# A change to a kernel

A Trainium2 kernel in raw Bass. Each change is traced through the code before it is run; then its result is given, and at the end why.

## The inputs

From the reference program:

~~~python
kernel_name = 'mk_seq_preln_d1_jaxref_r4_2fe606'
~~~

The reference program's inputs, by name, type and shape:

~~~text
L0_attn_hidden_states: float32 [1, 4096, 1024]
L0_attn_in_proj_w: float32 [1024, 4096]
L0_attn_conv_w: float32 [2048, 4]
L0_attn_conv_b: float32 [2048]
L0_attn_x_proj_w: float32 [96, 2048]
L0_attn_dt_proj_w: float32 [2048, 64]
L0_attn_dt_bias: float32 [2048]
L0_attn_A_log: float32 [2048, 16]
L0_attn_D_param: float32 [2048]
L0_attn_out_proj_w: float32 [1024, 2048]
L0_attn_dt_ln_w: float32 [64]
L0_attn_B_ln_w: float32 [16]
L0_attn_C_ln_w: float32 [16]
L0_ffn_q_scales: float32 [1024, 32]
L0_ffn_q_vals: int32 [1024, 32, 32]
L0_ffn_bias: float32 [1024]
~~~

## The kernel

This version passes the check below. Parts that the changes do not touch are left out, as marked.

~~~python
from contextlib import ExitStack
import concourse.bass as bass
from concourse import mybir
ALU = mybir.AluOpType
ACT = mybir.ActivationFunctionType
AX = mybir.AxisListType
F32 = mybir.dt.float32
I32 = mybir.dt.int32
ds = bass.ds
P = 128
L, H, DIN, N, R, KC = 4096, 1024, 2048, 16, 64, 4
QB = 32
G0, G1, SPARE = range(3)
T = 256
NC = L // T
TT = T // P
KH = H // P
PAIRS = DIN // (2 * P)
TILES = DIN // P
E = R + 2 * N
NQ = 4
GW = NQ * T
HALF = GW // 2
EPS_LN = 1e-5
EPS_RMS = 1e-6
ZERO_POINT = 128.0
class Stages:
    def __init__(self, c, looped=False):
        self.c = c
        self.parity = c % 2
        self.looped = looped
        self.scan = looped or 0 <= c < NC
        self.inproj = looped or 0 <= c + 1 < NC
        self.outproj = looped or 0 <= c - 1 < NC
        self.ffn = looped or 0 <= c - 2 < NC
        self.norm1 = looped or 0 <= c + 2 < NC
    def x_job(self, last):
        return self.looped or 0 <= self.c + (2 if last else 1) < NC
    def next_scan(self, last):
        return self.inproj if last else self.scan
    def jobs(self, bank, j):
        last = j == PAIRS - 1
# ... lines 43 to 58 left out
    def steps(self):
        return range(PAIRS - 1 if self.c == -2 else 0, PAIRS)
def after(n):
    return max(n, 0) + 1 if isinstance(n, int) else n + 1
def landed(n):
    return 16 * after(n)
LOOP = range(2, NC - 2)
def bank_uses(st, c, bank, j, job=None):
    def uses(i):
        one = Stages(i)
        return sum(len(one.jobs(bank, k)) for k in one.steps())
# ... lines 70 to 78 left out
def iterations(eng, body):
    for c in range(-2, LOOP[0]):
        body(Stages(c), c)
    with eng.Fori(LOOP[0] // 2, (LOOP[-1] + 1) // 2) as two:
        for parity in range(2):
            body(Stages(LOOP[0] + parity, looped=True), 2 * two + parity)
    for c in range(LOOP[-1] + 1, NC + 2):
        body(Stages(c), c)
def steps(eng, c, step):
    if isinstance(c, int) and c == -2:
        step(PAIRS - 1)
        return
    step(0)
    with eng.Fori(1, PAIRS - 2) as j:
        step(j)
    step(PAIRS - 2)
    step(PAIRS - 1)
def build_program(nc, x, win, wout, wf_codes, wf_scales, ffn_bias, xproj, dtw_in, convw_in, convb_in,
                  dtb_in, alog_in, dparam_in, lnw_in, out):
    ctx = ExitStack()
    with ctx:
        def sb(name, shape, dt=F32):
            return ctx.enter_context(nc.sbuf_tensor(name, shape, dt))
        def pb(name, shape):
            return ctx.enter_context(nc.psum_tensor(name, shape, F32))
        sems = []
        def sem(name):
            sems.append(ctx.enter_context(nc.semaphore(name)))
            return sems[-1]
        dma_sems = []
        def dsem(name):
            dma_sems.append(ctx.enter_context(nc.semaphore(name)))
            return dma_sems[-1]
        xc_dram = nc.dram_tensor("xc_scratch", (NC * PAIRS, P, 2 * T), F32, kind="Internal").ap()
        wf_dram = nc.dram_tensor("wf_scratch", (KH, P, KH * P), F32, kind="Internal").ap()
        bc_dram = nc.dram_tensor("bc_scratch", (NC, 2 * N, T), F32, kind="Internal").ap()
# ... lines 115 to 130 left out
        hstate = sb("hstate", [P, TILES * N])
# ... lines 132 to 165 left out
        hps = pb("hps", [P, GW])
# ... lines 167 to 186 left out
        conv, mx_dve, xc_ready, scans, hcs = (sem("conv"), sem("mx_dve"), sem("xc_ready"), sem("scans"),
                                                       sem("hcs"))
# ... lines 189 to 202 left out
            def _(sp):
                for s in sems:
                    sp.sem_inc(s, 1)
                for s in dma_sems:
                    sp.sem_inc(s, 16)
# ... lines 208 to 215 left out
        def _(sp):
# ... lines 217 to 224 left out
            def iteration(st, c):
                if st.scan and not st.inproj:
                    sp.wait_ge(xc_st, landed(NC * PAIRS))
                if st.outproj:
                    sp.wait_ge(out_st, landed(c - 2))
                    sp.dma_start(x2[:, 1 - st.parity, :].rearrange("p (t h) -> p t h", t=TT),
                                 x_rows[c - 1]).then_inc(xres_in, 16)
                def step(j):
                    S = c * PAIRS + j
# ... lines 234 to 257 left out
                    def next_z():
                        if nx.next_scan(nx_last):
                            sp.wait_ge(dt_mm, after(S + 2))
                            sp.dma_start(dtw[:], dtw_in[j_x]).then_inc(dtw_in_s, 16)
                            sp.wait_ge(z_mm, after(S + 2))
                            sp.dma_start(wz[:].rearrange("p a b -> p (a b)"), win[j_x + PAIRS]).then_inc(wz_in, 16)
                    def next_f():
                        if nx.ffn:
                            sp.wait_ge(wf_st, landed(KH))
                            sp.wait_ge(f_mm, after(S - 2 * PAIRS + 1))
                            sp.dma_start(wf[:].rearrange("p a b -> p (a b)"), wf_dram[jn]).then_inc(wf_in, 16)
                    def next_b(q):
                        if st.scan:
                            sp.wait_ge(dbxs, after(8 * S + NQ + q + 1))
                        sp.dma_start(bb[:, NQ * q:NQ * (q + 1), :].rearrange("p n t -> p (n t)"),
                                     bc_dram[c + 1, NQ * q:NQ * (q + 1), :].rearrange("n t -> (n t)")
                                     .partition_broadcast(P)).then_inc(bb_in[q], 16)
                    def next_c(q):
                        if st.scan:
                            sp.wait_ge(hcs, after(16 * S + 2 * (NQ + q) + 2))
                        sp.dma_start(cb[:, NQ * q:NQ * (q + 1), :].rearrange("p n t -> p (n t)"),
                                     bc_dram[c + 1, N + NQ * q:N + NQ * (q + 1), :].rearrange("n t -> (n t)")
                                     .partition_broadcast(P)).then_inc(cb_in[q], 16)
                    if last and st.inproj:
                        sp.wait_ge(ss_evac, after(c + 2))
                        sp.dma_start(bc_dram[c + 1], ssmT[R:E, :]).then_inc(bc_st, 16)
# ... lines 284 to 288 left out
                    next_z()
                    if last and st.inproj:
                        next_b(2)
                        next_c(2)
                        next_b(3)
                    next_f()
                    if last and st.inproj:
                        next_c(3)
                    if first and st.norm1:
                        sp.wait_ge(l1_tr, after(4 * (c + 2)))
                        sp.wait_ge(l2_tr, after(4 * (c - 1)))
                        sp.dma_start(xrow[:], x_rows[c + 2]).then_inc(xrow_in, 16)
                    if last and st.ffn:
                        sp.wait_ge(g1_free, after(bank_uses(st, c + 1, G1, 0)))
                        sp.dma_start(out_rows[c - 2], x2[:, st.parity, :].rearrange("p (t h) -> p t h", t=TT)
                                     ).then_inc(out_st, 16)
                steps(sp, c, step)
            iterations(sp, iteration)
            sp.wait_ge(out_st, landed(NC))
        @block.gpsimd
        def _(pool):
            nc.gpsimd.memset(ident[:], 0.0).then_inc(id_zero, 1)
            nc.gpsimd.memset(eps_ln[:], EPS_LN).then_inc(zeroed, 1)
            nc.gpsimd.memset(eps_rms[:], EPS_RMS).then_inc(zeroed, 1)
            nc.gpsimd.memset(hstate[:], 0.0).then_inc(zeroed, 1)
            nc.gpsimd.memset(xhist[:], 0.0).then_inc(zeroed, 1)
            nc.gpsimd.memset(ssm[:], 0.0).then_inc(zeroed, 1)
            pool.wait_ge(id_zero, after(1))
            nc.gpsimd.affine_select(out=ident[:], in_=ident[:], compare_op=ALU.not_equal, fill=1.0, base=0,
                                    pattern=[[-1, P]], channel_multiplier=1).then_inc(id_ready, 1)
            def group_of_b(S, k, chunk):
                a, q = divmod(k, NQ)
                pool.wait_ge(scans, after(16 * S + 2 * (k - 1)))
                pool.wait_ge(bb_in[q], landed(chunk + 1))
                if k == 0:
                    pool.wait_ge(dtx_ready, after(S + 1))
                nc.gpsimd.tensor_tensor(
                    dbx[:, k % 2, :].rearrange("p (n t) -> p n t", n=NQ),
                    dtx[:, a * T:(a + 1) * T].unsqueeze(1).to_broadcast([P, NQ, T]),
                    bb[:, NQ * q:NQ * (q + 1), :], ALU.mult).then_inc(dbxs, 1)
            def group_sum(S, k):
                pool.wait_ge(hcs, after(16 * S + 2 * k + 2))
                pool.wait_ge(sum_mm, after(8 * S + k - 3))
                nc.gpsimd.tensor_tensor(half[:, k % 4, :], hc[:, k % 2, 0:HALF], hc[:, k % 2, HALF:GW],
                                        ALU.add).then_inc(halves, 1)
            def iteration(st, c):
                def step(j):
                    S = c * PAIRS + j
                    first, pre, last = (isinstance(j, int) and j == n for n in (0, PAIRS - 2, PAIRS - 1))
                    zz = st.next_scan(last)
                    def add_bias(tt):
                        if first and st.ffn:
                            pool.wait_ge(l2_ready, after(c - 1))
                            pool.wait_ge(consts_in, landed(8))
                            rows = x2[:, st.parity, tt * H:(tt + 1) * H]
                            nc.gpsimd.tensor_tensor(rows, rows, biasb[:], ALU.add).then_inc(bias_add, 1)
                    if st.scan:
                        for k in range(1, 7):
                            group_of_b(S, k, c)
                            group_sum(S, k - 1)
                            if k >= 5:
                                add_bias(k - 5)
                        group_of_b(S, 7, c)
                    elif st.ffn:
                        add_bias(0)
                        add_bias(1)
                    if zz:
                        pool.wait_ge(dt_ready, after(S + 2))
                        pool.wait_ge(xc_in, landed(S + 2))
                        pool.wait_ge(dbxs, after(8 * (S + 1)))
                        nc.gpsimd.tensor_tensor(dtx[:], dt[:, (j + 1) % 2, :], xcs[:, (j + 1) % 2, :],
                                                ALU.mult).then_inc(dtx_ready, 1)
                        group_of_b(S + 1, 0, c + 1 if last else c)
                    if st.scan:
                        group_sum(S, 6)
                        group_sum(S, 7)
                if st.scan:
                    steps(pool, c, step)
                elif st.inproj:
                    step(PAIRS - 1)
                elif st.ffn:
                    step(0)
            iterations(pool, iteration)
        @block.tensor
        def _(pe):
            def transposes(src, tt, i, g, done):
                for m in range(4):
                    kk = 4 * (i % 2) + m
                    mm = nc.tensor.transpose(g[:, m * P:(m + 1) * P], src[:, tt, kk * P:(kk + 1) * P], ident[:])
                mm.then_inc(done, 1)
            pe.wait_ge(id_ready, after(1))
            pe.wait_ge(l1_ready, after(1))
            for i in range(4):
                if i >= 2:
                    pe.wait_ge((spare_free, g0_free)[i % 2], after(1))
                transposes(xrow, i // 2, i, (spare1, g0)[i % 2], l1_tr)
            def iteration(st, c):
                def step(j):
                    S = c * PAIRS + j
                    first, pre, last = (isinstance(j, int) and j == n for n in (0, PAIRS - 2, PAIRS - 1))
                    zz = st.next_scan(last)
                    def earlier(bank, job):
                        return after(bank_uses(st, c, bank, j, job))
                    spare = ysum[:, ds((j + 1) % 2 * 2 * T, 2 * T)]
                    scanned = Stages(c - 1).scan if first and isinstance(c, int) else st.scan
                    def group_sum(SG, j_sum, k):
                        a, q = divmod(k, NQ)
                        pe.wait_ge(halves, after(8 * SG + k + 1))
                        for i in range(2):
                            mm = nc.tensor.matmul(ysum[:, ds(j_sum % 2 * 2 * T + a * T, T)], ident[:],
                                                  half[:, k % 4, i * T:(i + 1) * T],
                                                  start=(q == 0 and i == 0), stop=(q == NQ - 1 and i == 1))
                        mm.then_inc(sum_mm, 1)
                    def group(k):
                        if not st.scan:
                            return
                        if k == 0:
                            pe.wait_ge(spare_free, earlier(SPARE, None))
                            pe.wait_ge(y_ready, after(S - 1))
                        group_sum(S, j, k)
                    def in_proj(w, parity, done):
                        for a in range(2):
                            for kk in range(KH):
                                mm = nc.tensor.matmul(g0[:, a * T:(a + 1) * T], w[:, kk, a * P:(a + 1) * P],
                                                      xnT[:, parity, kk, :], start=(kk == 0), stop=(kk == KH - 1))
                        mm.then_inc(done, 1)
                    def dt_proj():
                        pe.wait_ge(dtw_in_s, landed(S + 2))
                        pe.wait_ge(ss_evac, after(c + 2 if last else c + 1))
                        pe.wait_ge(y_dve, after(S))
                        pe.wait_ge(spare_free, earlier(SPARE, "dt"))
                        for a in range(2):
                            mm = nc.tensor.matmul(spare[:, a * T:(a + 1) * T], dtw[:, a * P:(a + 1) * P],
                                                  ssmT[0:R, :], start=True, stop=True)
                        mm.then_inc(dt_mm, 1)
                    def out_proj(part):
                        if not st.outproj:
                            return
                        if part == 0:
                            pe.wait_ge(wo_in, landed(S - PAIRS + 1))
                            pe.wait_ge(y_ready, after(c * PAIRS - 1))
                            pe.wait_ge(g1_free, earlier(G1, "o"))
                        if part == 3:
                            pe.wait_ge(y_ready, after(c * PAIRS))
                        for kt in range(part * TILES // 4, (part + 1) * TILES // 4):
                            mm = nc.tensor.matmul(g1[:, 0:T], wo[:, kt, :],
                                                  ybuf[:, (1 - st.parity) * PAIRS + kt // 2,
                                                       (kt % 2) * T:(kt % 2 + 1) * T],
                                                  start=(kt == 0), stop=(kt == TILES - 1))
                        if part == 3:
                            mm.then_inc(o_mm, 1)
                    def ffn(tt):
                        if not st.ffn:
                            return
                        if tt == 0:
                            pe.wait_ge(wf_in, landed(S - 2 * PAIRS + 1))
                            pe.wait_ge(l2_evac, after(4 * (c - 1)))
                            pe.wait_ge(g1_free, earlier(G1, "f"))
                        for kk in range(KH):
                            mm = nc.tensor.matmul(g1[:, tt * P:(tt + 1) * P], x2nT[:, kk, tt * P:(tt + 1) * P],
                                                  wf[:, kk, :], start=(kk == 0), stop=(kk == KH - 1))
                        if tt == TT - 1:
                            mm.then_inc(f_mm, 1)
                    def norm2(i):
                        if not (first and st.ffn):
                            return
                        if i == 0:
                            pe.wait_ge(l2_ready, after(c - 1))
                            pe.wait_ge(y_dve, after(min(S, NC * PAIRS) if isinstance(S, int) else S))
                        pe.wait_ge((spare_free, g0_free)[i % 2], earlier((SPARE, G0)[i % 2], f"l2t{i}"))
                        transposes(xrow, i // 2, i, (spare, g0)[i % 2], l2_tr)
                    def norm1(i):
                        if not (pre and st.norm1):
                            return
                        if i == 0:
                            pe.wait_ge(l1_ready, after(c + 3))
                            pe.wait_ge(y_dve, after(S))
                        pe.wait_ge((spare_free, g0_free)[i % 2], earlier((SPARE, G0)[i % 2], f"l1t{i}"))
                        transposes(xrow, i // 2, i, (spare, g0)[i % 2], l1_tr)
                    if st.x_job(last):
                        pe.wait_ge(wx_in, landed(S + PAIRS + 2))
                        pe.wait_ge(l1_evac, after(4 * (c + 3 if last else c + 2)))
                        pe.wait_ge(g0_free, earlier(G0, "x"))
                        in_proj(wx, st.parity if last else 1 - st.parity, x_mm)
                    if scanned and not (first and isinstance(c, int) and c == 0):
                        group_sum(S - 1, j + 1, 6)
                        group_sum(S - 1, j + 1, 7)
                    if st.inproj:
                        pe.wait_ge(g1_free, earlier(G1, "xp"))
                        pe.wait_ge(xc_ready, after(S + PAIRS + 1))
                        for tt in range(TT):
                            for a in range(2):
                                mm = nc.tensor.matmul(g1[:, tt * E:(tt + 1) * E],
                                                      xcn[:, a * T + tt * P:a * T + (tt + 1) * P],
                                                      xprojw[:, 2 * j + a, :], start=(a == 0), stop=(a == 1))
                        mm.then_inc(xp_mm, 1)
                    group(0)
                    out_proj(0)
                    out_proj(1)
                    group(1)
                    if zz and not first and not last:
                        dt_proj()
                    norm2(0)
                    out_proj(2)
                    norm2(1)
                    if last and st.inproj:
                        pe.wait_ge(rms_ready, after(c + 2))
                        pe.wait_ge(g0_free, earlier(G0, "nt"))
                        for tt in range(TT):
                            mm = nc.tensor.transpose(g0[0:E, tt * P:(tt + 1) * P], ssn[:, tt, :], ident[:])
                        mm.then_inc(ss_tr, 1)
                    out_proj(3)
                    norm2(2)
                    group(2)
                    norm2(3)
                    if zz and last:
                        dt_proj()
                    if zz:
                        pe.wait_ge(wz_in, landed(S + 2))
                        pe.wait_ge(g0_free, earlier(G0, "z"))
                        in_proj(wz, 1 - st.parity if last else st.parity, z_mm)
                    group(3)
                    if zz and first:
                        dt_proj()
                    if st.outproj:
                        pe.wait_ge(o_evac, after(S - PAIRS + 1))
                        pe.wait_ge(g1_free, earlier(G1, "ot"))
                        for tt in range(TT):
                            mm = nc.tensor.transpose(g1[:, tt * P:(tt + 1) * P], ostage[:, tt * P:(tt + 1) * P],
                                                     ident[:])
                        mm.then_inc(o_tr, 1)
                    group(4)
                    ffn(0)
                    group(5)
                    norm1(0)
                    ffn(1)
                    norm1(1)
                    norm1(2)
# ... lines 527 to 530 left out
        def _(act):
# ... lines 532 to 535 left out
            def rstd(mv, r, stats, ln, ready, n):
                act.wait_ge(stats, after(n))
                nc.scalar.activation(r[:], mv[:, :, 1], ACT.Ln, bias=eps_ln[:]).then_inc(ln, 1)
                act.wait_ge(ln, after(n))
                nc.scalar.activation(r[:], r[:], ACT.Exp, scale=-0.5).then_inc(ready, 1)
            def norm_evac(dst, n, i, spare, tr, evac):
                act.wait_ge(tr, after(n + i + 1))
                src = spare if i % 2 == 0 else g0[:]
                nc.scalar.copy(dst[:, 4 * (i % 2):4 * (i % 2) + 4, (i // 2) * P:(i // 2 + 1) * P],
                               src.rearrange("p (k t) -> p k t", k=4)).then_inc(evac, 1)
                act.wait_ge(evac, after(n + i + 1))
                act.sem_inc((spare_free, g0_free)[i % 2], 1)
            rstd(mv1, rstd1, l1_stats, l1_ln, l1_r, 1)
            for i in range(4):
                norm_evac(xnT[:, 0], 0, i, spare1, l1_tr, l1_evac)
            def iteration(st, c):
                def step(j):
                    S = c * PAIRS + j
                    first, pre, last = (isinstance(j, int) and j == n for n in (0, PAIRS - 2, PAIRS - 1))
                    SX = S + PAIRS + 1
                    SN = S + 1
                    zz = st.next_scan(last)
                    jn = 0 if last else j + 1
                    def group(k):
                        if not st.scan:
                            return
                        a, q = divmod(k, NQ)
                        if k == 0:
                            act.wait_ge(dt_ready, after(S + 1))
                            act.wait_ge(a_ready, after(1))
                        for b in range(2):
                            act.wait_ge(scans, after(16 * S + 2 * k + b - 1))
                            for i in range(2):
                                n = NQ * q + 2 * b + i
                                at = (2 * b + i) * T
                                ins = nc.scalar.activation(dA[:, at:at + T], dt[:, j % 2, a * T:(a + 1) * T], ACT.Exp,
                                                           scale=a_neg[:, ds((2 * j + a) * N + n, 1)])
                            ins.then_inc(exps, 1)
                    def x_taps():
                        act.wait_ge(x_mm, after(SX + 1))
                        act.wait_ge(conv, after(6 * SX))
                        nc.scalar.copy(xpre[:, :, 0:KC - 1], xhist[:, ds(2 * jn, 2), :]).then_inc(hist_read, 1)
                        act.wait_ge(hist_read, after(SX + 1))
                        g = g0[:].rearrange("p (a t) -> p a t", a=2)
                        nc.scalar.copy(xpre[:, :, KC - 1:], g)
                        nc.scalar.copy(xhist[:, ds(2 * jn, 2), :], g[:, :, T - KC + 1:T]).then_inc(x_evac, 1)
                        act.wait_ge(x_evac, after(SX + 1))
                        act.sem_inc(g0_free, 1)
                        act.wait_ge(xp_mm, after(SX))
                        act.wait_ge(xc_st, landed(SX))
                        for a in range(2):
                            ins = nc.scalar.activation(xcn[:, a * T:(a + 1) * T], xpre[:, a, 0:T], ACT.Identity,
                                                       bias=convb[:, ds(2 * jn + a, 1)],
                                                       scale=convw[:, ds((2 * jn + a) * KC, 1)])
                        ins.then_inc(tap0, 1)
                    def x_sigmoid():
                        act.wait_ge(conv, after(6 * SX + 6))
                        act.wait_ge(xc_ready, after(SX))
                        nc.scalar.activation(ux[:], xcn[:], ACT.Abs).then_inc(ux_act, 1)
                        act.wait_ge(ux_act, after(3 * SX + 1))
                        nc.scalar.activation(ux[:], ux[:], ACT.Exp, scale=-1.0).then_inc(ux_act, 1)
                        act.wait_ge(ux_act, after(3 * SX + 2))
                        nc.scalar.activation(ux[:], ux[:], ACT.Ln, bias=1.0).then_inc(ux_act, 1)
                    def dt_softplus():
                        act.wait_ge(dt_mm, after(SN + 1))
                        act.wait_ge(dt_ready, after(SN))
                        act.wait_ge(dtx_ready, after(SN - 1))
                        for a in range(2):
                            b = dtb[:, ds(2 * jn + a, 1)]
                            g = ysum[:, ds((j + 1) % 2 * 2 * T + a * T, T)]
                            nc.scalar.activation(ud[:, a * T:(a + 1) * T], g, ACT.Abs, bias=b)
                            ins = nc.scalar.activation(dt[:, (j + 1) % 2, a * T:(a + 1) * T], g, ACT.Relu, bias=b)
# ... lines 608 to 616 left out
                    def z_out():
                        act.wait_ge(z_mm, after(SN + 1))
                        act.wait_ge(y_ready, after(SN - 1))
                        nc.scalar.copy(gate[:, (j + 1) % 2, :], g0[:]).then_inc(z_evac, 1)
                        act.wait_ge(z_evac, after(SN + 1))
                        act.sem_inc(g0_free, 1)
                    def z_sigmoid():
                        act.wait_ge(z_evac, after(SN + 1))
                        act.wait_ge(dt_ready, after(SN + 1))
                        act.sem_inc(z_go, 1)
                        nc.scalar.activation(uz[:], gate[:, (j + 1) % 2, :], ACT.Abs).then_inc(uz_act, 1)
                        act.wait_ge(uz_act, after(3 * SN + 1))
                        nc.scalar.activation(uz[:], uz[:], ACT.Exp, scale=-1.0).then_inc(uz_act, 1)
                        act.wait_ge(uz_act, after(3 * SN + 2))
                        nc.scalar.activation(uz[:], uz[:], ACT.Ln, bias=1.0).then_inc(uz_act, 1)
                    def norm1(i):
                        if pre and st.norm1:
                            if i == 0:
                                act.wait_ge(z_mm, after((c + 1) * PAIRS))
                            norm_evac(xnT[:, st.parity], 4 * (c + 2), i, spare1, l1_tr, l1_evac)
                    def norm2(i):
                        if first and st.ffn:
                            if i == 0:
                                act.wait_ge(f_mm, after(PAIRS * (c - 2)))
                            norm_evac(x2nT, 4 * (c - 2), i, spare1, l2_tr, l2_evac)
                    group(0)
                    if st.inproj:
                        act.wait_ge(xc_ready, after(SX))
                        act.dma_start(xc_dram[S + PAIRS], xcn[:]).then_inc(xc_st, 16)
                    group(1)
                    if st.scan:
                        act.wait_ge(mz_dve, after(S + 1))
                        nc.scalar.activation(uz[:], uz[:], ACT.Exp).then_inc(sz_act, 1)
                    if first and st.ffn:
                        rstd(mv2, rstd2, l2_stats, l2_ln, l2_r, c - 1)
                    group(2)
                    if last and st.inproj:
                        act.wait_ge(rms_dve, after(3 * (c + 1) + 3))
                        nc.scalar.activation(ssq[:, 0:2], ssq[:, 0:2], ACT.Ln, bias=eps_rms[:], scale=1.0 / R)
# ... lines 656 to 678 left out
                    if st.outproj:
                        act.wait_ge(o_mm, after(S - PAIRS + 1))
                        act.wait_ge(o_tr, after(S - PAIRS))
                        nc.scalar.copy(ostage[:], g1[:, 0:T]).then_inc(o_evac, 1)
                        act.wait_ge(o_evac, after(S - PAIRS + 1))
                        act.sem_inc(g1_free, 1)
# ... lines 685 to 688 left out
                    group(5)
                    if zz and first:
                        dt_softplus()
                    group(6)
                    if zz:
                        z_out()
                        if not first:
                            z_sigmoid()
                    if st.x_job(last):
                        act.wait_ge(mx_dve, after(SX + 1))
                        nc.scalar.activation(ux[:], ux[:], ACT.Exp).then_inc(sx_act, 1)
                    group(7)
                    if zz and first:
                        z_sigmoid()
                    for i in range(4):
                        norm1(i)
                steps(act, c, step)
            iterations(act, iteration)
        @block.vector
        def _(dve):
            def stats(rows, bst, mv, mid, done, n):
                for tt in range(TT):
                    for h in range(2):
                        ins = nc.vector.bn_stats(bst[:, tt, 6 * h:6 * h + 6], rows(tt, h))
                ins.then_inc(mid, 1)
                dve.wait_ge(mid, after(n))
                dve.sem_inc(aggr_go, 1)
                for tt in range(TT):
                    ins = nc.vector.bn_aggr(mv[:, tt, :], bst[:, tt, :])
                ins.then_inc(done, 1)
            def norm1_stats(chunk):
                dve.wait_ge(xrow_in, landed(chunk + 1))
                stats(lambda tt, h: xrow[:, tt, h * 512:(h + 1) * 512], bst1, mv1, l1_dve, l1_stats, chunk + 1)
            def norm1_apply(chunk):
                dve.wait_ge(l1_r, after(chunk + 1))
                for tt in range(TT):
                    ins = nc.vector.tensor_scalar(xrow[:, tt, :], xrow[:, tt, :], mv1[:, tt, 0:1], rstd1[:, tt:tt + 1],
                                                  ALU.subtract, ALU.mult)
                ins.then_inc(l1_ready, 1)
            dve.wait_ge(a_exp, after(1))
            nc.vector.tensor_scalar(a_neg[:], a_neg[:], -1.0, None, ALU.mult).then_inc(a_ready, 1)
            norm1_stats(0)
            norm1_apply(0)
            dve.wait_ge(zeroed, after(5))
            def iteration(st, c):
                def step(j):
                    S = c * PAIRS + j
                    first, pre, last = (isinstance(j, int) and j == n for n in (0, PAIRS - 2, PAIRS - 1))
                    SX = S + PAIRS + 1
                    SN = S + 1
                    zz = st.next_scan(last)
                    jn = 0 if last else j + 1
                    def group(k):
                        if not st.scan:
                            return
                        a, q = divmod(k, NQ)
                        dve.wait_ge(dbxs, after(8 * S + k + 1))
                        for b in range(2):
                            dve.wait_ge(hcs, after(16 * S + 2 * k + b - 1))
                            dve.wait_ge(exps, after(16 * S + 2 * k + b + 1))
                            for m in (2 * b, 2 * b + 1):
                                ins = nc.vector.tensor_tensor_scan(
                                    hps[:, m * T:(m + 1) * T], dA[:, m * T:(m + 1) * T],
                                    dbx[:, k % 2, m * T:(m + 1) * T],
                                    hstate[:, ds((2 * j + a) * N + NQ * q + m, 1)], ALU.mult, ALU.add)
                            ins.then_inc(scans, 1)
                        dve.wait_ge(cb_in[q], landed(c + 1))
                        dve.wait_ge(halves, after(8 * S + k - 1))
                        for b in range(2):
                            dve.wait_ge(scans, after(16 * S + 2 * k + b + 1))
                            nc.vector.tensor_scalar(hstate[:, ds((2 * j + a) * N + NQ * q + 2 * b, 2)],
                                                    hps[:, b * HALF + T - 1:(b + 1) * HALF:T], 1.0, None, ALU.mult)
                            nc.vector.tensor_tensor(hc[:, k % 2, b * HALF:(b + 1) * HALF],
                                                    hps[:, b * HALF:(b + 1) * HALF],
                                                    cb[:, NQ * q + 2 * b:NQ * q + 2 * b + 2, :]
                                                    .rearrange("p n t -> p (n t)"), ALU.mult).then_inc(hcs, 1)
                    def y_gate(SP):
                        dve.wait_ge(xc_in, landed(SP + 1))
                        dve.wait_ge(sum_mm, after(8 * (SP + 1)))
                        dve.wait_ge(gate_ready, after(SP + 1))
                        for a in range(2):
                            ins = nc.vector.scalar_tensor_tensor(
                                scr[:, a * T:(a + 1) * T], xcs[:, (j + 1) % 2, a * T:(a + 1) * T],
                                dparam[:, ds(2 * ((j + PAIRS - 1) % PAIRS) + a, 1)],
                                ysum[:, ds(((j + 1) % 2) * 2 * T + a * T, T)], ALU.mult, ALU.add)
                        ins.then_inc(y_dve, 1)
                        dve.wait_ge(y_dve, after(SP + 1))
                        dve.wait_ge(o_mm, after(PAIRS * (c - 1)))
                        at = (1 - st.parity) * PAIRS + PAIRS - 1 if first else st.parity * PAIRS + j - 1
                        nc.vector.tensor_tensor(ybuf[:, ds(at, 1), :].rearrange("p a t -> p (a t)"),
                                                scr[:], gate[:, (j + 1) % 2, :], ALU.mult).then_inc(y_ready, 1)
                    def taps():
                        dve.wait_ge(tap0, after(SX + 1))
                        for i in range(6):
                            tap, a = 1 + i // 2, i % 2
                            if i >= 2:
                                dve.wait_ge(conv, after(6 * SX + i - 1))
                            nc.vector.scalar_tensor_tensor(
                                xcn[:, a * T:(a + 1) * T], xpre[:, a, tap:tap + T],
                                convw[:, ds((2 * jn + a) * KC + tap, 1)], xcn[:, a * T:(a + 1) * T],
                                ALU.mult, ALU.add).then_inc(conv, 1)
                    def dt_finish():
                        dve.wait_ge(ld_act, after(2 * SN + 2))
                        nc.vector.scalar_tensor_tensor(scr[:], scr[:], 1.0, ud[:], ALU.subtract, ALU.subtract
                                                       ).then_inc(dt_dve, 1)
                        nc.vector.tensor_tensor(ld[:], dt[:, (j + 1) % 2, :], ld[:], ALU.add).then_inc(dt_dve, 1)
                        dve.wait_ge(dt_dve, after(2 * SN + 2))
                        nc.vector.tensor_tensor(dt[:, (j + 1) % 2, :], ld[:], scr[:], ALU.subtract
                                                ).then_inc(dt_ready, 1)
                    def x_exponent():
                        dve.wait_ge(ux_act, after(3 * SX + 3))
                        nc.vector.scalar_tensor_tensor(ux[:], xcn[:], 0.0, ux[:], ALU.min, ALU.subtract
                                                       ).then_inc(mx_dve, 1)
                    def z_exponent():
                        dve.wait_ge(uz_act, after(3 * S + 3))
                        nc.vector.scalar_tensor_tensor(uz[:], gate[:, j % 2, :], 0.0, uz[:], ALU.min, ALU.subtract
                                                       ).then_inc(mz_dve, 1)
                    def x_silu():
                        dve.wait_ge(sx_act, after(SX + 1))
                        nc.vector.tensor_tensor(xcn[:], xcn[:], ux[:], ALU.mult).then_inc(xc_ready, 1)
                    def z_silu():
                        dve.wait_ge(sz_act, after(S + 1))
                        nc.vector.tensor_tensor(gate[:, j % 2, :], gate[:, j % 2, :], uz[:], ALU.mult
                                                ).then_inc(gate_ready, 1)
                    def block_add(chunk_parity, idx, col, before):
                        dve.wait_ge(before, after(idx + 1))
                        blk = x2[:, chunk_parity, :].rearrange("p (t h) -> p t h", t=TT)[:, :, ds(col * P, P)]
                        nc.vector.tensor_tensor(blk, g1[:, 0:TT * P].rearrange("p (t h) -> p t h", t=TT), blk, ALU.add
                                                ).then_inc(g1_free, 1)
                    def add_out_proj():
                        dve.wait_ge(xres_in, landed(c))
                        block_add(1 - st.parity, S - PAIRS, j, o_tr)
                    def add_ffn(SF, col):
                        dve.wait_ge(bias_add, after(2 * (c - 1)))
                        block_add(st.parity, SF - 2 * PAIRS, col, f_mm)
                    def add_x_proj():
                        dve.wait_ge(xp_mm, after(SX))
                        dve.wait_ge(ssm_clear, after(c + 1))
                        nc.vector.tensor_tensor(ssm[:], g1[:, 0:TT * E].rearrange("p (t e) -> p t e", t=TT), ssm[:],
                                                ALU.add).then_inc(g1_free, 1)
                    def rms_norms():
                        sq = scr[:, 0:TT * E].rearrange("p (t e) -> p t e", t=TT)
                        n = 3 * (c + 1)
                        dve.wait_ge(g1_free, after(bank_uses(st, c, G1, j, "xp") + 1))
                        dve.wait_ge(y_ready, after(S))
                        nc.vector.tensor_tensor(sq, ssm[:], ssm[:], ALU.mult).then_inc(rms_dve, 1)
                        dve.wait_ge(rms_dve, after(n + 1))
                        nc.vector.tensor_reduce(ssq[:, 0:2], sq[:, :, 0:R], AX.X, ALU.add).then_inc(rms_dve, 1)
                        nc.vector.tensor_reduce(ssq[:, 2:6].rearrange("p (t g) -> p t g", t=TT),
                                                sq[:, :, R:E].rearrange("p t (g n) -> p t g n", g=2), AX.X, ALU.add
                                                ).then_inc(rms_dve, 1)
                    def rms_apply():
                        dve.wait_ge(rms_r, after(c + 2))
                        dve.wait_ge(o_tr, after(c * PAIRS - 1))
                        nc.vector.tensor_tensor(ssn[:, :, 0:R], ssm[:, :, 0:R],
                                                ssq[:, 0:2].unsqueeze(2).to_broadcast([P, TT, R]), ALU.mult)
                        nc.vector.tensor_tensor(ssn[:, :, R:E].rearrange("p t (g n) -> p t g n", g=2),
                                                ssm[:, :, R:E].rearrange("p t (g n) -> p t g n", g=2),
                                                ssq[:, 2:6].rearrange("p (t g) -> p t g", t=TT).unsqueeze(3)
                                                .to_broadcast([P, TT, 2, N]), ALU.mult).then_inc(rms_ready, 1)
                        dve.wait_ge(rms_ready, after(c + 2))
                        nc.vector.memset(ssm[:], 0.0).then_inc(ssm_clear, 1)
                    def norm2_stats():
                        dve.wait_ge(g1_free, after(bank_uses(st, c, G1, 0)))
                        rows = x2[:, st.parity, :]
                        stats(lambda tt, h: rows[:, tt * H + h * 512:tt * H + (h + 1) * 512], bst2, mv2, l2_dve,
                              l2_stats, c - 1)
                    def norm2_apply():
                        dve.wait_ge(l2_r, after(c - 1))
                        dve.wait_ge(l1_tr, after(4 * (c + 2) if st.norm1 or isinstance(c, int) and c + 1 < NC else 4 * NC))
                        rows = x2[:, st.parity, :]
                        for tt in range(TT):
                            ins = nc.vector.tensor_scalar(xrow[:, tt, :], rows[:, tt * H:(tt + 1) * H], mv2[:, tt, 0:1],
                                                          rstd2[:, tt:tt + 1], ALU.subtract, ALU.mult)
                        ins.then_inc(l2_ready, 1)
                    def dequantise():
                        dve.wait_ge(codes_in, landed(j + 1))
                        dve.wait_ge(wf_st, landed(j))
                        nc.vector.tensor_scalar(dequant, codes, -ZERO_POINT, None, ALU.add).then_inc(deq_a, 1)
                        dve.wait_ge(deq_a, after(j + 1))
                        dve.wait_ge(scales_in, landed(4 * (j + 1)))
                        nc.vector.tensor_tensor(dequant, dequant, scales, ALU.mult).then_inc(deq_b, 1)
                    if isinstance(c, int) and c == -1:
                        dequantise()
                    group(0)
                    if st.ffn and not first:
                        add_ffn(S - 1, j - 1)
                    if st.scan:
                        z_exponent()
                    if first and st.ffn:
                        norm2_stats()
                    group(1)
                    if (st.scan and not (first and isinstance(c, int) and c == 0)) or (
                            first and isinstance(c, int) and c == NC):
                        y_gate(S - 1)
                    if st.inproj:
                        add_x_proj()
                        if last:
                            rms_norms()
                    group(2)
                    if last and st.inproj:
                        rms_apply()
                    if first and st.ffn:
                        norm2_apply()
                    if st.scan:
                        z_silu()
                    group(3)
                    if st.x_job(last):
                        taps()
                    if pre and st.norm1:
                        norm1_stats(c + 2)
                    group(4)
                    if zz and not first and not last:
                        dt_finish()
                    group(5)
                    if st.outproj:
                        add_out_proj()
                    if zz and last:
                        dt_finish()
                    if st.x_job(last):
                        x_exponent()
                    if pre and st.norm1:
                        norm1_apply(c + 2)
                    group(6)
                    if zz and first:
                        dt_finish()
                    group(7)
                    if st.x_job(last):
                        x_silu()
                    if last and st.ffn:
                        add_ffn(S, j)
                steps(dve, c, step)
            iterations(dve, iteration)
_IN_SHAPES = None
def _lay_out(inputs):
    import numpy as np
    def arr(name):
        return np.asarray(inputs[name])
    def by_tile(a):
        a = a.reshape(TILES, P, -1)
        return a.transpose(1, 0, 2).reshape(P, -1)
    w = arr("L0_attn_in_proj_w").reshape(KH, P, 2 * PAIRS, 2 * P)
    wo = arr("L0_attn_out_proj_w").reshape(KH, P, TILES, P)
    codes = arr("L0_ffn_q_vals").reshape(KH, P, KH, P)
    scales = arr("L0_ffn_q_scales").reshape(KH, P, KH, P // QB)
    laid = {
        "x": arr("L0_attn_hidden_states").reshape(L, H),
        "win": w.transpose(2, 1, 0, 3).reshape(2 * PAIRS, P, KH * 2 * P),
        "wout": wo.transpose(0, 3, 2, 1).reshape(KH, P, TILES * P),
        "wf_codes": codes.transpose(0, 3, 2, 1).reshape(KH, P, KH * P),
        "wf_scales": scales.transpose(0, 3, 2, 1).reshape(KH, P // QB, KH * P),
# ... lines 940 to 950 left out
def kernel(**inputs):
    import concourse.bacc as bacc
    from concourse.bass_utils import run_bass_kernel_spmd
    nc = bacc.Bacc("TRN2", target_bir_lowering=False, num_devices=1)
    laid = _lay_out(inputs)
    arrays = {f"in_{k}": v for k, v in laid.items()}
    args = [nc.dram_tensor(f"in_{k}", v.shape, mybir.dt.from_np(v.dtype), kind="ExternalInput").ap()
            for k, v in laid.items()]
    out = nc.dram_tensor("out_0", (L, H), F32, kind="ExternalOutput").ap()
    build_program(nc, *args, out)
    r = run_bass_kernel_spmd(nc, [arrays], core_ids=[0])
    return r.results[0]["out_0"].reshape(1, L, H)
~~~

## The check

Each version is built for the chip and then run in the instruction-level simulator with its race detector on. The run must end, and the outputs must be finite and agree with the reference within bounds. A version can fail by a data race, a semaphore race, a deadlock, NaN or inf, wrong values, a read of memory that it has not written, or a refusal by the build. The simulator fills memory that was never written with NaN and refuses most reads of bytes that still belong to an earlier tile. The race detector takes semaphore waits and drains, with what follows from them, as order. Queue order serves between TensorE's matmuls and transposes, except in the row-tile case below; on another engine it does not order a compute instruction's write after an earlier compute instruction's read, whatever the distance. It also counts as data races, when nothing orders them, two engines on one PSUM bank and 32-partition quadrant, reads included; two matmuls from different row tiles of one tiling mode into one bank and quadrant; and two Pool instructions in which different Q7 cores both read or both write the same 16 partitions, the cores being counted from each operand's start partition. A wait on an engine's compute instruction covers its earlier compute instructions. Most reads of SBUF or PSUM bytes last written under another tensor's name are refused, padding included.

## Change 1, to the kernel above

~~~diff
--- before.py
+++ after.py
@@ -343,13 +343,17 @@
                             rows = x2[:, st.parity, tt * H:(tt + 1) * H]
                             nc.gpsimd.tensor_tensor(rows, rows, biasb[:], ALU.add).then_inc(bias_add, 1)
                     if st.scan:
-                        for k in range(1, 7):
+                        for k in range(1, 8):
                             group_of_b(S, k, c)
-                            group_sum(S, k - 1)
-                            if k >= 5:
+                            if k >= 2:
+                                group_sum(S, k - 2)
+                            elif not (first and isinstance(c, int) and c == 0):
+                                group_sum(S - 1, 7)
+                            if k in (5, 6):
                                 add_bias(k - 5)
-                        group_of_b(S, 7, c)
-                    elif st.ffn:
+                    elif isinstance(c, int) and c == NC:
+                        group_sum(S - 1, 7)
+                    if not st.scan and st.ffn:
                         add_bias(0)
                         add_bias(1)
                     if zz:
@@ -361,7 +365,6 @@
                         group_of_b(S + 1, 0, c + 1 if last else c)
                     if st.scan:
                         group_sum(S, 6)
-                        group_sum(S, 7)
                 if st.scan:
                     steps(pool, c, step)
                 elif st.inproj:
@@ -484,10 +487,10 @@
                         mm.then_inc(xp_mm, 1)
                     group(0)
                     out_proj(0)
+                    if zz and not first and not last:
+                        dt_proj()
                     out_proj(1)
                     group(1)
-                    if zz and not first and not last:
-                        dt_proj()
                     norm2(0)
                     out_proj(2)
                     norm2(1)
@@ -560,6 +563,13 @@
                         if not st.scan:
                             return
                         a, q = divmod(k, NQ)
+                        if k > 0:
+                            before = (2 * j) * N + NQ * (k - 1)
+                        elif first:
+                            before = TILES * N - NQ
+                        else:
+                            before = (2 * j) * N - NQ
+                        none_before = k == 0 and first and isinstance(c, int) and c == 0
                         if k == 0:
                             act.wait_ge(dt_ready, after(S + 1))
                             act.wait_ge(a_ready, after(1))
@@ -570,6 +580,9 @@
                                 at = (2 * b + i) * T
                                 ins = nc.scalar.activation(dA[:, at:at + T], dt[:, j % 2, a * T:(a + 1) * T], ACT.Exp,
                                                            scale=a_neg[:, ds((2 * j + a) * N + n, 1)])
+                                if i == 0 and not none_before:
+                                    nc.scalar.copy(hstate[:, ds(before + 2 * b, 2)],
+                                                   hps[:, b * HALF + T - 1:(b + 1) * HALF:T])
                             ins.then_inc(exps, 1)
                     def x_taps():
                         act.wait_ge(x_mm, after(SX + 1))
@@ -756,8 +769,6 @@
                         dve.wait_ge(halves, after(8 * S + k - 1))
                         for b in range(2):
                             dve.wait_ge(scans, after(16 * S + 2 * k + b + 1))
-                            nc.vector.tensor_scalar(hstate[:, ds((2 * j + a) * N + NQ * q + 2 * b, 2)],
-                                                    hps[:, b * HALF + T - 1:(b + 1) * HALF:T], 1.0, None, ALU.mult)
                             nc.vector.tensor_tensor(hc[:, k % 2, b * HALF:(b + 1) * HALF],
                                                     hps[:, b * HALF:(b + 1) * HALF],
                                                     cb[:, NQ * q + 2 * b:NQ * q + 2 * b + 2, :]
@@ -878,13 +889,13 @@
                     if first and st.ffn:
                         norm2_stats()
                     group(1)
+                    if st.inproj:
+                        add_x_proj()
                     if (st.scan and not (first and isinstance(c, int) and c == 0)) or (
                             first and isinstance(c, int) and c == NC):
                         y_gate(S - 1)
-                    if st.inproj:
-                        add_x_proj()
-                        if last:
-                            rms_norms()
+                    if last and st.inproj:
+                        rms_norms()
                     group(2)
                     if last and st.inproj:
                         rms_apply()
~~~

### Trace

1. Hunks in order.
 - Pool loop: range goes to 8. `group_sum` lags by two groups, and `group_sum(S - 1, 7)` moves to the next step's k=1 or to chunk NC. Touches hc, half, hcs, sum_mm, halves.
 - Pool tail: `group_sum(S, 7)` removed.
 - TensorE: middle-step `dt_proj()` moves ahead of `out_proj(1)` and `group(1)`. Touches ysum's spare half, dt_mm, y_dve, spare_free.
 - ScalarE `group`: new index `before` and flag `none_before`.
 - ScalarE `group`: new `nc.scalar.copy` from hps (PSUM) into hstate (SBUF).
 - VectorE `group`: the `tensor_scalar` that carried hps into hstate is removed.
 - VectorE step: `add_x_proj()` moves ahead of `y_gate(S - 1)`; `rms_norms()` stays after both.

2. Pool counts. hcs gains 16 per step and halves gains 8. For S=0: k=1 does group_of_b(0,1) and no sum; k=2 gives sum 0, and so on to k=7 giving sum 5. Then `group_sum(S, 6)` runs in the tail. Step S=1 adds sum 7 of S=0 at its k=1. The order 0..7 is kept, so halves counts 8 per step. In a middle step S=20, `group_sum(19, 7)` waits on hcs after(304+16)=321, which is step 19's last hc. At c == NC the `elif` supplies sum 7 of the last step, and its `step(0)` is reached because `st.ffn` is true. Then `if not st.scan and st.ffn` adds both biases; with scan on, k in (5, 6) adds tt 0 and 1. Bias count is unchanged.

3. Can the lag deadlock? VectorE group k waits `halves, after(8 * S + k - 1)`, which needs sum k-2. Pool issues group_of_b(S,k) and then sum k-2. group_of_b(S,k) waits scans 16S+2(k-1), meaning group k-2's scans are finished, and these do not need sum k-2. For S, k=1: halves must reach 8S, which is sum 7 of S-1. Pool issues that right after group_of_b(S,1), whose scans wait is 16S, all of step S-1. Step S-1's hc(7) needs sum 5, already issued in that step. No cycle appears here.

4. Does half get overwritten early? Slot k%4 is guarded by `sum_mm, after(8 * S + k - 3)`, i.e. TensorE has consumed sum k-4. For the moved sum 7 with S-1 this is sum 3 of that step, issued by TensorE in `group(3)`. hc[k%2] reuse is guarded by halves count 8S+k-1. Both guards use the same counts as the shifted calls deliver.

5. TensorE consumer: `group_sum(S - 1, j + 1, 7)` waits halves 8(S-1)+8. Pool delivers it after group_of_b(S,1), needing bb_in[1] for the chunk. For a chunk change that load is queued in the previous last step; some SP lines there are left out. The gating quantities printed (dbxs, ss_evac) come from the previous step, so no printed line closes a loop.

6. Moved dt_proj: it waits `y_dve, after(S)`, from `y_gate(S - 1)`. That VectorE call follows group(1) and add_x_proj. Group(1) on VectorE needs halves, dbxs and exps only. y_gate needs sum_mm 8S, issued at the top of the TensorE step; add_x_proj needs xp_mm, also issued before dt_proj. So waiting earlier on TensorE does not starve them. The spare half is the other parity's half of ysum, whose last reader is y_gate(S-1), covered by that y_dve wait.

7. add_x_proj ahead of y_gate: it reads g1 after xp_mm and adds into ssm, none of which y_gate writes. rms_norms uses scr, and still comes after y_gate with its `y_ready, after(S)` wait. The G1 order xp, then o, is unchanged in this printed order; `jobs` and `bank_uses` are partly left out but untouched.

8. Index of the new copy. Group k writes group k-1's state: k=4 gives before = 2jN+12, the last four of tile a=0; k=5 gives 2jN+16, tile a=1. k=0, middle j gives 2jN-4, the previous pair's last four; at j=0 it is TILES*N-4 = 252, from the previous chunk's last pair. With b, two columns each. Source `hps[:, b * HALF + T - 1:(b + 1) * HALF:T]` is columns 255 and 511 of half b: two elements, matching `ds(before + 2 * b, 2)`. ScalarE may read fp32 PSUM and write SBUF, so the operands are legal.

9. Does the state arrive before hps is overwritten? The copy sits at i == 0, before the second Exp whose `ins.then_inc(exps, 1)` VectorE awaits prior to scan(k,b). A wait on that covers the earlier copy, so the overwrite and the next chunk's hstate read are ordered. The copy itself follows `scans, after(16 * S + 2 * k + b - 1)`, completion of scan(k-1,b), so the value read is written and the old hstate has been read. Values look right.

10. Which other access touches that bank meanwhile? hps is `pb("hps", [P, GW])`: 1024 fp32, 4096 bytes, two 2 KiB banks, half b in bank b. VectorE's hc `tensor_tensor` of group k-1 also reads `hps[:, b * HALF:(b + 1) * HALF]`. The Trainium skill's PSUM page states that ScalarE and VectorE on one bank and quadrant collide, read against read included. So an order between these two reads is required.

11. Is there one? Take S=0, k=1, b=0. ScalarE waits scans after(16*0+2*1+0-1)=after(1)=2: initial 1 plus scan(0,0). VectorE's order is scan(0,0), scan(0,1), then waits on cb_in, halves and scans, then hc(0,b=0) reading bank 0. ScalarE's scans wait does not cover hc(0,0), which comes later on VectorE. Conversely hc(0,0) waits on no exps value of group 1; VectorE's wait for exps 16S+2k+1 of group 1 comes only after both hc of group 0.

12. Does a side wait close it? Between ScalarE's group(0) and group(1) stands only `act.wait_ge(xc_ready, after(SX))`, an event of the prior step's x_silu, which precedes group(0) on VectorE. cb_in comes from an SP load not dependent on ScalarE's copy. Pool's halves wait there is after(-1), which is 1, already met. mz_dve comes only after ScalarE's group(1). Nothing orders the copy and hc(0,0) either way.

13. For b=1, the ScalarE wait is scans after(2)=3, scan(0,1) complete, and hc(0,1) is again later on VectorE without a link. Group 4 to 7 repeats the pattern, in every scanned step. Before this diff, the state carry was on VectorE, the same engine as hc, and ScalarE had no printed read of hps in `group`.

14. Weighing: Pool, TensorE and VectorE reorderings close by counts, and the numerical state carry is correct. The unordered ScalarE and VectorE reads of hps's bank b stand in the first scanned step and depend on no schedule for being unordered. The forecast is a data race of the PSUM bank kind, first between ScalarE's copy in group 1 and VectorE's hc multiply of group 0.

Verdict before the run: it fails with a data race (chance of passing: 4 in 100).

### Result

The version failed with a data race.

~~~text
PsumBankConflict: PSUM bank conflict (core 0): Activation READ(hps) and the earlier DVE READ(hps) both use PSUM bank 2, partitions 0-31, and nothing orders them: the earlier instruction is DVE instruction #127 and engine Activation is only synchronized with DVE instructions through #124.
Prior Instruction I-14321 : DVE TensorTensor wait:S[scans]>=2 out=[dt.float32@hc_set:[[2048, 128], [1, 512]]] in=[dt.float32@hps_set:[[1024, 128], [1, 512]], dt.float32@cb_set:[[4096, 128], [1, 512]]] op=AluOpType.mult  update:S[hcs]++1
Current Instruction I-7966 : ACT TensorCopy out=[dt.float32@hstate_set:[[256, 128], [1, 2]]] in=[dt.float32@hps_set+255:[[1024, 128], [256, 2]]] 
~~~

## Trying a fix

Step 11 names this fault: DVE #127, the hc multiply waiting `scans` >= 2, against the Activation copy from `hps_set+255` on PSUM bank 2, with Activation synchronized only through #124. The copy needs a wait on that multiply; `hcs` counts it under the same number.

~~~diff
--- before.py
+++ after.py
@@ -575,5 +575,5 @@
                             act.wait_ge(a_ready, after(1))
                         for b in range(2):
-                            act.wait_ge(scans, after(16 * S + 2 * k + b - 1))
+                            act.wait_ge(hcs, after(16 * S + 2 * k + b - 1))
                             for i in range(2):
                                 n = NQ * q + 2 * b + i
~~~

Count 16S+2k+b-1 of `hcs` is the multiply of group k-1, half b, which itself waits for that half's scans, so the `dA` reuse stays covered. New requirements are only `cb_in` and `halves` through group k-3; Pool supplies that sum before `group_of_b(S, k)`, so no printed cycle appears. The scan of group k still waits on `exps` behind the copy. A deadlock through left-out lines, or a second hidden race, remains the smaller risk. Chance of passing: 85 in 100.

The patched version passed the check.

The run confirms that the `hcs` wait orders the copy behind the multiply: a cure, not tried on a chip. It orders more than the fault needs: the first Exp of each half, which reads no `hps`, also waits. The forecast's "New requirements are only `cb_in` and `halves`" is false: for b=0 the multiply also follows scan(k-1, b=1) and its `exps`. With the `scans` wait kept before the first Exp for the reuse of `dA`, the `hcs` wait could stand just before the copy; that form was not run.

## Why change 1 failed

Two engines on one PSUM bank and quadrant need an order, reads included, by the check and the Trainium skill's PSUM page. Before the change the carry `tensor_scalar` and the product were both on VectorE, so no second engine read `hps` in `group`. That page measured ScalarE-read with VectorE-read raising `PSUM_COLLISION`, mostly with wrong data, when they overlap. Whether these two overlap on a chip is not run.

The trace in hindsight. Step 11 decided it, with "after(1)=2: initial 1 plus scan(0,0)"; steps 10 and 12 supplied the bank rule and the missing side wait.

Step 10's "half b in bank b" and step 11's "bank 0" hold only as counts inside `hps`: the message prints bank 2 for half 0.

Step 13's "in every scanned step" was not traced. Lines between later ScalarE groups are left out, and the message shows only the first pair. Step 5 rested partly on left-out SP lines, and step 7 leaned on left-out `jobs` and `bank_uses`. Step 6's "needs halves, dbxs and exps only" is false: VectorE's `group` also waits for `cb_in[q]`, a DMA from SP, and for its own `hcs` and `scans`. This does not touch the verdict.

The patched version keeps the Pool lag, the earlier `dt_proj()`, the moved `add_x_proj()` and the carry on ScalarE, and it passed, so the doubts about steps 5 and 7 are settled for the patched version, in the simulator only. No second fault showed.

To carry over. When a PSUM access moves to another engine, list every access by any other engine to that bank and quadrant and find an order through waits or drains against each, reads included; a wait on the producing scan does not cover a later reader.
